# A change to a kernel

A Trainium2 kernel in raw Bass for eight cores. Each change is traced through the code before it is run; then its result is given, and at the end why.

## The inputs

From the reference program:

~~~python
kernel_name = 'mk_prb_d1_jaxref_1024_49d7ec'
~~~

The reference program's inputs, by name, type and shape, before any split over the cores:

~~~text
L0_attn_x: float32 [8, 2048, 1024]
L0_attn_norm_w: float32 [1024]
L0_attn_v_w: float32 [1024, 1024]
L0_attn_v_b: float32 [1024]
L0_attn_mx_w: float32 [3200, 1024]
L0_attn_mx_b: float32 [3200]
L0_attn_h_w: float32 [1024, 1024]
L0_attn_h_b: float32 [1024]
L0_attn_gamma: float32 [2, 128]
L0_attn_beta: float32 [2, 128]
L0_attn_alpha_rb: float32 [1, 128]
L0_attn_beta_rb: float32 [1, 128]
L0_attn_xproj_w: float32 [96, 1024]
L0_attn_dt_w: float32 [1024, 64]
L0_attn_dt_b: float32 [1024]
L0_attn_A_log: float32 [1024, 16]
L0_attn_D_p: float32 [1024]
L0_ffn_gate_w: float32 [1024, 64]
L0_ffn_shared_gate_w: float32 [1024, 1]
L0_ffn_shared_gate_up_w: float32 [1024, 4096]
L0_ffn_shared_down_w: float32 [2048, 1024]
L0_ffn_expert_gate_up_w: float32 [64, 1024, 1024]
L0_ffn_expert_down_w: float32 [64, 512, 1024]
~~~

## The kernel

This version passes the check below. Parts that the changes do not touch are left out, as marked.

~~~python
import numpy as np
import ml_dtypes
import concourse.bass as bass
import concourse.mybir as mybir
from concourse.bass import IndirectOffsetOnAxis
from concourse.bass_utils import run_bass_kernel_spmd
from contextlib import ExitStack
F32 = mybir.dt.float32
BF16 = mybir.dt.bfloat16
U32 = mybir.dt.uint32
AF = mybir.ActivationFunctionType
OP = mybir.AluOpType
AX = mybir.AxisListType
NCORES = 8
B, L, D = 8, 2048, 1024
# ... lines 16 to 18 left out
E = 64
CAP = 512
# ... lines 21 to 25 left out
NO = L // 128
DROP = 65536.0
def _host_arrays(inputs):
# ... lines 29 to 47 left out
    be = np.asarray(inputs["L0_attn_beta_rb"], f32).reshape(ZDIM)
# ... lines 49 to 54 left out
    a["sel"] = np.tile(np.eye(32, dtype=f32), (3, 1)).astype(ml_dtypes.bfloat16)
# ... lines 56 to 67 left out
    a["identity"] = np.eye(128, dtype=f32)
    a["identity_bf"] = np.eye(128, dtype=ml_dtypes.bfloat16)
    a["ones_f"] = np.ones((128, 128), f32)
# ... lines 71 to 77 stand in the diff
    ang = np.arange(L, dtype=np.float64)[:, None] * freqs[None, :]
    a["cos2"] = asc(np.concatenate([np.cos(ang).T, np.cos(ang).T], 0).astype(f32))
    a["sin2"] = asc(np.concatenate([-np.sin(ang).T, np.sin(ang).T], 0).astype(f32))
    return a
class Region:
    def __init__(self, tensor, start, words):
        self.t, self.off, self.end = tensor, start, start + words
    def raw(self, words):
        a = self.t[:, self.off:self.off + words]
        self.off += (words + 15) & ~15
        assert self.off <= self.end, (self.off, self.end)
        return a
    def f32(self, *shape):
        a = self.raw(int(np.prod(shape)))
        return a.rearrange("p (a c) -> p a c", a=shape[0]) if len(shape) == 2 else a
    def u32(self, *shape):
        return self.raw(int(np.prod(shape))).bitcast(U32)
    def bf(self, *shape):
        n = int(np.prod(shape))
        a = self.raw((n + 1) // 2).bitcast(BF16)[:, :n]
        return a.rearrange("p (a c) -> p a c", a=shape[0]) if len(shape) == 2 else a
def build_program():
# ... lines 100 to 103 left out
    def S(name):
        if name not in sem_table:
            sem_table[name] = spare.pop(0) if spare else stk.enter_context(nc.semaphore(name))
        return sem_table[name]
    din = {}
    def dram_in(name, shape, dt=F32):
        din[name] = nc.dram_tensor(name, list(shape), dt, kind="ExternalInput").ap()
        return din[name]
    x_own = dram_in("x_own", (L, D))
    for i in range(NCORES):
        dram_in(f"xr{i}", (1024, 2048))
    for nm, shp in [
# ... lines 116 to 121 left out
        ("gate_w", (128, 8 * E)), ("sg_w", (128, 8)), ("sgu_w", (16 * 128, 8 * 256)), ("sdown_w", (ISH, D)),
# ... lines 123 to 135 stand in the diff
    xn_own_d = dram_t("xn_own_d", (L, D), BF16)
    xn2T_d = dram_t("xn2T_d", (D, L))
    base_d = dram_t("base_d", (L, D))
    rT_d = dram_t("rT_d", (D, L))
    mxT_d = dram_t("mxT_d", (D, L), BF16)
    v_d = dram_t("v_d", (L, D), BF16)
    gtab_d = dram_t("gtab_d", (E * CAP, 1), U32)
    out_all = dram_t("out_all", (E * CAP, D), BF16)
    L_d = dram_t("L_d", (D, L))
    psum = stk.enter_context(nc.psum_tensor("psum", [128, 4096], F32))
    pb = [psum[:, i * 512:(i + 1) * 512] for i in range(8)]
    AR = 50688
    ar = stk.enter_context(nc.sbuf_tensor("ar", [128, AR], F32))
    def small(name, shape, dt=F32):
        return stk.enter_context(nc.sbuf_tensor(name, list(shape), dt))
    consts = []
# ... lines 152 to 155 left out
    c_ident = const("identity", (128, 128))
# ... lines 157 to 176 left out
    norm_w = const("norm_w", (128, 8))
# ... lines 178 to 180 left out
    s_rstd = s_rs[:, 0:NO]
    s_s2 = s_rs[:, NO:2 * NO]
    s_rp1 = s_rs[:, 2 * NO:3 * NO]
    s_nmr = small("s_nmr", (128, NO))
    s_qg = small("s_qg", (128, 1))
    s_qb = small("s_qb", (128, 1))
    s_gx = small("s_gx", (128, NO * 8), U32)
# ... lines 188 to 191 left out
    A = Region(ar, 0, AR - 1024)
    s_onesf = A.f32(128)
    s_onesb = c_onesb[:, :]
    s_tri = A.bf(128)
    s_before = A.bf(7, 128)
    s_gate = A.f32(8, E)
    s_gwc = A.bf(8, E)
    s_sgw = A.bf(8)
# ... lines 200 to 203 left out
    s_xnT = A.bf(8, L)
    at_x2T = A.off
    s_x2T = A.bf(8, L)
    at_xc = A.off
    s_xc = [A.f32(8, 512) for _ in range(2)]
    at_x2c = A.off
    s_x2c = A.f32(8, 512)
    at_vw = A.off
    s_vw = A.bf(8, D)
# ... lines 213 to 225 stand in the diff
    s_dg = [A.f32(128) for _ in range(6)]
    s_m8 = A.f32(8, 8)
    s_m8o = A.f32(NO, 8)
    s_ixo = A.u32(NO * 8)
# ... lines 230 to 232 left out
    s_masko = A.bf(NO, E)
    s_bse = A.f32(E)
    s_e512 = A.f32(E)
    s_pf = s_rep
    s_V = Region(ar, at_xnb, NO * E).f32(NO, E)
# ... lines 238 to 240 left out
    s_e8 = Region(ar, at_dg + 512, NO * 8).f32(NO, 8)
    s_ws = A.f32(NO)
    s_sg = A.f32(NO)
# ... lines 244 to 249 stand in the diff
    s_sdw = o.bf(16, D)
    o = Region(ar, at_x2c, 4096)
    s_wgu = [o.bf(8, 256) for _ in range(4)]
# ... lines 253 to 275 stand in the diff
    turn = {}
    for what, i in SEQ:
        if what in ("XP", "V", "UP", "DN"):
# ... lines 279 to 285 left out
    with nc.Block() as block:
# ... lines 287 to 289 left out
        def store_ln(s, i):
# ... lines 291 to 313 stand in the diff
            s.dma_start(out=s_before, in_=din["before"].rearrange("p (b c) -> p b c", b=7)).then_inc(S("const_in"), 16)
# ... lines 315 to 332 stand in the diff
                    if i >= 2:
                        s.wait_ge(S("pair_free"), turn["DN", i - 2] + 1)
                    s.dma_start(out=s_xb[i % 2], in_=x_own[i * 128:(i + 1) * 128, :]).then_inc(S(f"xb_in{i % 2}"), 16)
                    if i >= 1:
                        store_dn(s, i - 1)
            store_dn(s, NO - 1)
# ... lines 339 to 344 stand in the diff
        def _(g):
            g.dma_start(out=s_xt[0], in_=din["xr0"][0:128, :].rearrange("p (c t) -> p c t", c=8)).then_inc(S("xt_in0"), 16)
            g.dma_start(out=w_xp, in_=din["xproj_wT"].rearrange("(hc p) f -> p hc f", p=128)).then_inc(S("w_in"), 16)
# ... lines 348 to 357 stand in the diff
                if what == "R":
                    while loaded < min(64, 4 * i + 8):
                        if loaded >= 4:
                            g.wait_ge(S("r_pe"), loaded - 3)
                        b, q = divmod(loaded, 8)
# ... lines 363 to 374 stand in the diff
                elif what == "UP":
                    hf, f, sd = i
                    if hf == 0 and f == 0 and sd == 0:
                        g.wait_ge(S("v_pe"), NO)
                        g.wait_ge(S("xp_pe"), NXP)
                        g.dma_start(out=s_sdw, in_=din["sdown_w"].rearrange("(c p) d -> p c d", p=128)).then_inc(S("sdw_in"), 16)
                    u = 16 * hf + f + 3
                    if sd == 1 and 4 <= u < 32:
# ... lines 383 to 397 stand in the diff
            for h in range(8):
                mm = t.matmul(pb[6][:, 0:E], s_onesf, s_gate[:, h, :], start=(h == 0), stop=(h == 7))
            mm.then_inc(S("gm_pe"), 1)
# ... lines 401 to 425 stand in the diff
                        count_pe(t, i - 1)
                elif what == "XP":
                    n = turn[what, i]
# ... lines 429 to 436 stand in the diff
                    for h in range(8):
# ... lines 438 to 447 stand in the diff
                    t.wait_ge(S("xp_act"), i + 1)
                    for q in range(4):
                        n = turn[what, (i, q)]
                        free_pair(t, n)
                        for m in range(2):
                            mm = t.matmul(PAIR[n % 2][m][:, :], w_dt[0:64, 2 * q + m, :], s_dtin[0:64, i * 512:(i + 1) * 512],
                                          start=True, stop=True)
                        mm.then_inc(S("dt_pe"), 1)
# ... lines 456 to 467 left out
                elif what == "UP":
# ... lines 469 to 475 left out
                    for m in range(2):
                        for h in range(8):
                            mm = t.matmul(PAIR[n % 2][m][:, :], s_wgu[u % 4][:, h, m * 128:(m + 1) * 128], s_xnT[:, h, cols],
                                          start=(h == 0), stop=(h == 7))
                    mm.then_inc(S("up_pe"), 1)
                elif what == "DN":
# ... lines 482 to 486 left out
                    for d in range(2):
                        for f in range(16):
                            mm = t.matmul(PAIR[n % 2][d][:, :], s_act[:, f, (i % 8) * 128:(i % 8 + 1) * 128],
                                          s_sdw[:, f, d * 512:(d + 1) * 512], start=(f == 0), stop=(f == 15))
# ... lines 491 to 509 stand in the diff
                if what == "ST":
                    a.wait_ge(S("rr_dve"), i + 1)
                    c4 = slice(4 * i, 4 * i + 4)
                    a.activation(s_rs[:, 0:2 * NO].rearrange("p (a c) -> p a c", a=2)[:, :, c4], s_rr[:, :, c4], AF.Sqrt).then_inc(S("sq_act"), 1)
# ... lines 514 to 536 stand in the diff
                    a.wait_ge(S("xp_pe"), i + 1)
# ... lines 538 to 544 stand in the diff
                    for q in range(4):
# ... lines 546 to 549 left out
                        for m in range(2):
                            g8 = 2 * q + m
                            op = a.activation(s_xc[i % 2][:, g8, :], PAIR[n % 2][m][:, :], AF.Sigmoid, scale=-1.0,
                                              bias=s_ndtb[:, g8:g8 + 1])
# ... lines 554 to 571 left out
                elif what == "UP":
# ... lines 573 to 578 stand in the diff
                elif what == "DN":
                    a.wait_ge(S(f"xb_in{i % 2}"), 16 * (i // 2 + 1))
                    a.activation(s_xb[i % 2], s_xb[i % 2], AF.Identity, bias=s_nmr[:, i:i + 1],
                                 scale=s_rp1[:, i:i + 1]).then_inc(S("xb_act"), 1)
                elif what == "FW":
                    a.wait_ge(S("nb_dve"), 1)
                    for k in range(NO):
                        op = a.activation(s_e8[:, k, :], s_m8o[:, k, :], AF.Exp, bias=s_nb[:, k:k + 1],
                                          scale=s_rstd[:, k:k + 1], accum_out=s_ws[:, k:k + 1])
# ... lines 588 to 592 left out
        def _(v):
            chain = S("dve_chain")
            n = 0
            v.wait_ge(S("const_in"), 16 * NC)
            v.tensor_scalar(s_ndtb[:, :], dt_b[:, :], -1.0, None, OP.mult).then_inc(S("ndtb"), 1)
            v.tensor_scalar(s_qg[:, :], g0[:, :], sc128, None, OP.mult)
            v.tensor_scalar(s_qb[:, :], b0[:, :], sc128, None, OP.mult)
            v.tensor_scalar(s_e512, c_iota64[:, :], 512.0, None, OP.mult)
            v.wait_ge(S("gm_pe"), 1)
            v.scalar_tensor_tensor(s_gwc, pb[6][:, 0:E].unsqueeze(1).broadcast_to([128, 8, E]), -1.0 / D, s_gate,
                                   OP.mult, OP.add).then_inc(S("gwc"), 1)
# ... lines 604 to 612 stand in the diff
                        n += 1
                    v.wait_ge(chain, n)
                    c4 = slice(4 * i, 4 * i + 4)
                    mean = s_mv[:, c4, 0]
                    var = s_mv[:, c4, 1]
                    v.tensor_scalar(s_tmp[:, c4], var, EPS, None, OP.add).then_inc(chain, 1)
# ... lines 619 to 626 left out
                    v.tensor_scalar(s_tmp[:, c4], s_tmp[:, c4], EPS, None, OP.add).then_inc(chain, 1)
# ... lines 628 to 631 left out
                    v.tensor_scalar(s_rp1[:, c4], s_rstd[:, c4], 1.0, None, OP.add).then_inc(chain, 1)
# ... lines 633 to 656 stand in the diff
                    for j in range(8):
                        v.max(m8[:, j, :], pl[:, j * E:(j + 1) * E]).then_inc(chain, 1)
                    n += 8
                    v.wait_ge(chain, n)
                    for j in range(8):
                        v.match_replace(s_rep[:, j * E:(j + 1) * E], m8[:, j, :], pl[:, j * E:(j + 1) * E], -3e38).then_inc(chain, 1)
# ... lines 663 to 703 left out
                elif what == "DN":
# ... lines 705 to 707 left out
                    if i == 0:
                        v.wait_ge(S("sg_act"), 1)
                    if i >= 2:
                        v.wait_ge(S(f"bo_out{i % 2}"), 16 * (i // 2))
                    for d in range(2):
                        cols = slice(d * 512, (d + 1) * 512)
                        op = v.scalar_tensor_tensor(s_bo[i % 2][:, cols], PAIR[nn % 2][d][:, :], s_sg[:, i:i + 1],
# ... lines 715 to 744 stand in the diff
                        q = 8 * i + j
                        if j >= 2:
                            v.wait_ge(chain, n - 1)
                        v.scalar_tensor_tensor(s_sc[j % 2], c_iota64[:, :], s_ixf[:, q:q + 1], s_V[:, i, :],
                                               OP.is_equal, OP.mult, accum_out=s_slot[:, q:q + 1]).then_inc(chain, 1)
                        n += 1
                    v.wait_ge(chain, n)
                    v.tensor_copy(s_gx[:, 8 * i:8 * i + 8], s_slot[:, 8 * i:8 * i + 8]).then_inc(S("gx"), 1)
                elif what == "FW":
# ... lines 754 to 761 left out
                    v.scalar_tensor_tensor(s_w8[:, :], s_slot, DROP, s_e8.rearrange("p k j -> p (k j)"),
                                           OP.is_lt, OP.mult).then_inc(chain, 1)
                    n += 1
    A = Region(ar, 0, AR - 1024)
# ... lines 766 to 769 left out
    s_xB = A.f32(1024)
# ... lines 771 to 778 stand in the diff
    s_eact = [A.bf(4, 512) for _ in range(2)]
# ... lines 780 to 785 stand in the diff
    PB, PC = psum[:, 0:1024], psum[:, 1024:2048]
    PG, PU, PT, PO = pb[4], pb[5], pb[6], pb[7]
    def scan_step(r):
        ph, q = divmod(r, 64)
        nn, g = divmod(q, 4)
        gh, c2 = divmod(ph, 2)
        return ph, c2, nn, g, (4 * gh + g) * NST + nn
    with nc.Block() as block:
        def load_uL(s, ph):
            gh, c2 = divmod(ph, 2)
            cols = slice(c2 * 1024, (c2 + 1) * 1024)
# ... lines 797 to 904 left out
        def _(s):
            for sem in of_first:
                s.sem_clear(sem)
            for half in range(2):
                if half:
                    s.wait_ge(S("gt_pe"), half)
                s.dma_start(out=s_gtraw, in_=gtab_d[half * 16384:(half + 1) * 16384, :].rearrange(
                    "(g i) x -> g (i x)", g=128)).then_inc(S("gt_in"), 16)
# ... lines 913 to 918 stand in the diff
            for q in range(2):
# ... lines 920 to 924 left out
            gather(g, last, 0)
            for ex in range(E):
                if ex + 1 < E:
                    gather(g, last, ex + 1)
# ... lines 929 to 934 stand in the diff
                t.wait_ge(S("gt_in"), 16 * (half + 1))
                if half:
                    t.wait_ge(S("gt_sb"), half)
                t.transpose(PT[:, 0:128], s_gtraw.bitcast(F32), c_ident[:, :]).then_inc(S("gt_pe"), 1)
# ... lines 939 to 1000 left out
        def _(v):
# ... lines 1002 to 1004 left out
            for r in range(NU):
# ... lines 1006 to 1032 left out
                v.tensor_tensor(s_hy, s_hh, PC, OP.mult).then_inc(S("scan_hy"), 1)
# ... lines 1034 to 1036 left out
                    v.wait_ge(S("scan_cry"), 64 * (ph // 2 + 1))
# ... lines 1038 to 1064 stand in the diff
    s_xh = [A.f32(512) for _ in range(2)]
# ... lines 1066 to 1069 left out
    s_snm = A.f32(NO)
# ... lines 1071 to 1089 stand in the diff
    PU, PH, PC, PT = pb[4], pb[5], pb[6], pb[7]
# ... lines 1091 to 1095 left out
    for G in range(5):
# ... lines 1097 to 1105 left out
    with nc.Block() as block:
        def load_g(s, G):
            s.dma_start(out=s_mxT[0], in_=mxT_d.rearrange("(g p) t -> p g t", p=128)[
                :, :, G * 512:(G + 1) * 512]).then_inc(S("mxg_in"), 16)
        def store(s, q):
            i, d = divmod(q, 2)
            s.wait_ge(S("fin"), q + 1)
            s.dma_start(out=y_out[i * 128:(i + 1) * 128, d * 512:(d + 1) * 512], in_=s_o[q % 2]).then_inc(S(f"y_out{q % 2}"), 16)
# ... lines 1114 to 1121 stand in the diff
            s.dma_start(out=s_bs[1][0:1, :], in_=din["hb_row"][:, 512:1024]).then_inc(S("brow_in"), 16)
            for cc in range(4):
                if cc:
                    s.wait_ge(S("rot"), 4 * cc)
                s.dma_start(out=s_csn, in_=din["cos2"][:, cc * 512:(cc + 1) * 512]).then_inc(S("cs_in"), 16)
                s.dma_start(out=s_sn2, in_=din["sin2"][:, cc * 512:(cc + 1) * 512]).then_inc(S("cs_in"), 16)
# ... lines 1128 to 1134 left out
            for what, i in ORDER:
# ... lines 1136 to 1147 left out
                elif what == "UH":
                    if i == 0:
                        s.wait_ge(S("b3_in"), 48)
                    for d in range(2):
# ... lines 1152 to 1154 left out
                        cols = slice(d * 512, (d + 1) * 512)
# ... lines 1156 to 1164 left out
                s.wait_ge(S(f"y_out{p}"), 16 * 16)
# ... lines 1166 to 1173 stand in the diff
            last = g.to_reg(E * CAP - 1)
            g.wait_ge(S("p1_pe"), NP1)
            for q in range(3):
                g.memset(s_crow[q], 0.0).then_inc(S("crow_zero"), 1)
# ... lines 1178 to 1426 left out
        before = np.zeros((128, 7, 128), ml_dtypes.bfloat16)
# ... lines 1428 to 1434 left out
~~~

## The check

Each version is built for the chip and then run in the instruction-level simulator with its race detector on. The run must end, and the outputs must be finite and agree with the reference within bounds. A version can fail by a data race, a semaphore race, a deadlock, NaN or inf, wrong values, a read of memory that it has not written, or a refusal by the build. The simulator fills memory that was never written with NaN and refuses most reads of bytes that still belong to an earlier tile.

## Change 1, to the kernel above

~~~diff
--- before.py
+++ after.py
@@ -71,7 +71,8 @@
     a["ones_bf"] = np.ones((128, 128), ml_dtypes.bfloat16)
     a["tri_excl_bf"] = np.triu(np.ones((128, 128), f32), 1).astype(ml_dtypes.bfloat16)
     a["diagmask_bf"] = np.triu(np.full((128, 128), -1e30, f32), 1).astype(ml_dtypes.bfloat16)
-    a["tokid"] = (np.arange(NO)[None, :] * 128 + np.arange(128)[:, None]).astype(np.uint32)
+    a["iota_bf"] = np.broadcast_to(np.arange(32, dtype=f32), (128, 32)).astype(ml_dtypes.bfloat16)
+    a["row1"] = np.arange(1, 129, dtype=f32).reshape(128, 1)
     a["iota64_row"] = np.broadcast_to(np.arange(64, dtype=f32), (128, 64)).copy()
     half = ZDIM // 2
     freqs = np.exp(np.arange(half, dtype=np.float64) * (-np.log(10000.0) / half))
@@ -123,13 +124,12 @@
         ("egu_w", (E, D, 2 * IEXP)), ("edown_w", (E, IEXP, D)),
         ("identity", (128, 128)), ("ones_f", (128, 128)),
         ("iota64_row", (128, 64)), ("mxb_row", (1, MXF)), ("hb_row", (1, D)),
-        ("cos2", (128, L)), ("sin2", (128, L)), ("cpool", (128, 8)),
+        ("cos2", (128, L)), ("sin2", (128, L)), ("cpool", (128, 8)), ("row1", (128, 1)),
     ]:
         dram_in(nm, shp)
     for nm, shp in [("tri_excl_bf", (128, 128)), ("ones_bf", (128, 128)), ("identity_bf", (128, 128)), ("diagmask_bf", (128, 128)),
-                    ("before", (128, 7 * 128)), ("sel", (96, 32))]:
+                    ("before", (128, 7 * 128)), ("iota_bf", (128, 32)), ("sel", (96, 32))]:
         dram_in(nm, shp, BF16)
-    dram_in("tokid", (128, NO), U32)
     y_out = nc.dram_tensor("y", [L, D], F32, kind="ExternalOutput").ap()
     def dram_t(name, shape, dt=F32):
         return nc.dram_tensor(name, list(shape), dt).ap()
@@ -213,13 +213,14 @@
     s_xt = [A.bf(8, 256) for _ in range(4)]
     at_xn = A.off
     s_xn = [A.f32(D) for _ in range(3)]
-    s_xn += [Region(ar, at_vw + q * D, D).f32(D) for q in range(4)]
+    s_xn += [Region(ar, at_xc + q * D, D).f32(D) for q in range(8)]
+    NX = len(s_xn)
     at_xnb = A.off
     s_xnb = [A.bf(D) for _ in range(2)]
     s_bn = [A.f32(2, 6) for _ in range(2)]
     s_mv = A.f32(NO, 2)
-    s_tok = A.u32(NO)
-    s_none = A.u32(E * CAP // 128)
+    s_row1 = A.f32(1)
+    s_iotab = A.bf(32)
     s_rr = A.f32(2, NO)
     s_tmp = A.f32(NO)
     at_dg = A.off
@@ -244,6 +245,15 @@
     s_bcs = [A.f32(512) for _ in range(2)]
     s_vo = [a.bitcast(BF16) for a in s_bcs]
     s_s1 = [Region(ar, at_dg, 512).f32(512), s_gate.rearrange("p h e -> p (h e)")]
+    o = Region(ar, at_xn, 3072)
+    s_oh = []
+    for _ in range(2):
+        s_oh.append((o.bf(32, 16), o.bf(32, 32), o.bf(32, 32), o.bf(32, 16)))
+    s_tab = Region(ar, at_xn + 256, 1024).f32(1024)
+    o = Region(ar, at_xn, 2048)
+    s_rnd, s_hif = [o.f32(NO, E) for _ in range(2)]
+    s_hi = Region(ar, at_dg, 512).bf(NO, E)
+    s_lo = s_gate.rearrange("p h e -> p (h e)").bitcast(BF16).rearrange("p (k e) -> p k e", k=NO)
     o = Region(ar, at_xc, 8192)
     s_act = o.bf(16, 1024)
     o = Region(ar, at_x2T, 8192)
@@ -253,23 +263,23 @@
     o = Region(ar, at_vw, 4096)
     s_xb = [o.f32(D) for _ in range(2)]
     s_bo = [o.f32(D) for _ in range(2)]
-    late = [(s_onesf, "ones_f"), (s_tri, "tri_excl_bf"), (s_tok, "tokid")]
+    late = [(s_onesf, "ones_f"), (s_tri, "tri_excl_bf"), (s_row1, "row1"), (s_iotab, "iota_bf")]
     NC = len(consts) + len(late) + 2
     SEQ = []
     SEQ += [("ST", 0), ("ST", 1), ("LN", 0), ("R", 0), ("ST", 2), ("LN", 1), ("R", 1), ("ST", 3), ("LN", 2), ("LN", 3)]
-    SEQ += [("XP", tc) for tc in range(4)] + [("G", 0)]
+    SEQ += [("P", 0)] + [("XP", tc) for tc in range(4)] + [("G", 0)]
     main = []
     for tc in range(4):
         main += [("DT", tc)] + [("V", 4 * tc + i) for i in range(4)]
     for hf in range(2):
         main += [("UP", (hf, f, s)) for f in range(16) for s in range(2)]
         main += [("DN", 8 * hf + k) for k in range(8)]
-    side = [("R", g) for g in range(2, 16)] + [("FB", 0)] + [("F", k) for k in range(NO)] + [("FW", 0)]
-    due = [3 * (g + 1) for g in range(14)] + [44] + [46 + k for k in range(NO)] + [64]
+    side = [(3 * (g + 1), ("R", g + 2)) for g in range(14)] + [(44, ("FB", 0))] + [(46 + k, ("F", k)) for k in range(NO)]
+    side += [(1 + n // 2, ("T", divmod(n, NO))) for n in range(2 * NO)] + [(64, ("FW", 0))]
+    side.sort(key=lambda d: d[0])
     for i, m in enumerate(main):
-        while side and due[0] <= i:
-            SEQ.append(side.pop(0))
-            due.pop(0)
+        while side and side[0][0] <= i:
+            SEQ.append(side.pop(0)[1])
         SEQ.append(m)
     assert not side
     PAIR = [(pb[1], pb[2]), (pb[3], pb[4])]
@@ -291,23 +301,23 @@
             cols = slice(i * 512, (i + 1) * 512)
             s.wait_ge(S("x2_dve"), 8 * (i + 1))
             s.dma_start(out=xn2T_d.rearrange("(h p) t -> p h t", p=128)[:, :, cols], in_=s_x2c).then_inc(S("x2_out"), 16)
-            if i < 2:
-                s.wait_ge(S("xnT_act"), i + 1)
-                for h in range(2):
-                    s.dma_start(out=s_xc[i][:, :, h * 256:(h + 1) * 256],
-                                in_=din["xr0"][(2 * (i + 2) + h) * 128:(2 * (i + 2) + h + 1) * 128, :].rearrange(
-                                    "p (c t) -> p c t", c=8)).then_inc(S(f"xc_in{i}"), 16)
+        def load_x(s, i):
+            for k in range(4 * i, 4 * i + 4):
+                if k >= NX:
+                    s.wait_ge(S("ln_pe"), 8 * ((k - NX) // 4 + 1))
+                s.dma_start(out=s_xn[k % NX], in_=x_own[k * 128:(k + 1) * 128, :]).then_inc(S(f"x_in{k % NX}"), 16)
         def store_dn(s, k):
             s.wait_ge(S("pair_free"), turn["DN", k] + 1)
             s.dma_start(out=base_d[k * 128:(k + 1) * 128, :], in_=s_bo[k % 2]).then_inc(S(f"bo_out{k % 2}"), 16)
         def count_pe(t, i):
             t.wait_ge(S("r_mask"), i + 1)
             if i == 2:
-                t.wait_ge(S("x2_dve"), 32)
+                t.wait_ge(S("sg_act"), 1)
             t.matmul(pb[0][:, :], s_before[:, i // 2 - 1, :], s_mask[i % 2], start=(i == 2), stop=(i == 15)).then_inc(S("cnt_pe"), 1)
         @block.sync
         def _(s):
-            for tt, src in consts:
+            load_x(s, 0)
+            for tt, src in consts[0::2]:
                 s.dma_start(out=tt[:, :], in_=src).then_inc(S("const_in"), 16)
             for tt, nm in late:
                 s.dma_start(out=tt, in_=din[nm]).then_inc(S("const_in"), 16)
@@ -315,18 +325,17 @@
             s.dma_start(out=s_gate, in_=din["gate_w"].rearrange("p (h e) -> p h e", h=8)).then_inc(S("const_in"), 16)
             for what, i in SEQ:
                 if what == "ST":
-                    for k in range(4 * i, 4 * i + 4):
-                        if k >= 7:
-                            s.wait_ge(S("xn_act"), k - 6)
-                        s.dma_start(out=s_xn[k % 7], in_=x_own[k * 128:(k + 1) * 128, :]).then_inc(S(f"x_in{k % 7}"), 16)
-                    if i == 0:
-                        for q in range(2):
-                            for h in range(2):
-                                s.dma_start(out=s_xc[q][:, :, h * 256:(h + 1) * 256],
-                                            in_=din["xr0"][(2 * q + h) * 128:(2 * q + h + 1) * 128, :].rearrange(
-                                                "p (c t) -> p c t", c=8)).then_inc(S(f"xc_in{q}"), 16)
+                    if i:
+                        load_x(s, i)
                 elif what == "LN":
                     store_ln(s, i)
+                elif what == "T" and i[1] == NO - 1:
+                    h = i[0]
+                    s.wait_ge(S("tab_dve"), h + 1)
+                    for e in range(8):
+                        s.dma_start(out=gtab_d.rearrange("(g e p i) x -> e p g (i x)", g=8, e=8, p=16)[e][:, 4 * h:4 * h + 4, :],
+                                    in_=s_tab.bitcast(U32).rearrange("p (g c) -> p g c", g=4)[
+                                        e * 16:(e + 1) * 16, :, e * 32:(e + 1) * 32]).then_inc(S("tab_out"), 16)
                 elif what == "DN":
                     if i == 0:
                         s.wait_ge(S("v_pe"), NO)
@@ -339,6 +348,7 @@
             for p in range(2):
                 s.wait_ge(S(f"bo_out{p}"), 16 * 8)
             s.wait_ge(S("x2_out"), 16 * 4)
+            s.wait_ge(S("tab_out"), 16 * 16)
             for p in range(2):
                 s.wait_ge(S(f"xno_out{p}"), 16 * 8)
         @block.gpsimd
@@ -348,10 +358,6 @@
             g.dma_start(out=w_dt[0:64], in_=din["dt_wT"].rearrange("r (c f) -> r c f", c=8)).then_inc(S("w_in"), 16)
             g.dma_start(out=s_sgw, in_=din["sg_w"]).then_inc(S("w_in"), 16)
             g.dma_start(out=w_vb[0:1], in_=din["v_b"]).then_inc(S("w_in"), 16)
-            last = g.to_reg(E * CAP - 1)
-            g.memset(s_none, L).then_inc(S("none_set"), 1)
-            g.wait_ge(S("none_set"), 1)
-            g.dma_start(out=gtab_d.rearrange("(p i) x -> p (i x)", p=128), in_=s_none).then_inc(S("none_out"), 16)
             g.wait_ge(S("const_in"), 16 * NC)
             loaded = 1
             for n, (what, i) in enumerate(SEQ):
@@ -363,12 +369,14 @@
                         g.dma_start(out=s_xt[loaded % 4], in_=din[f"xr{b}"][q * 128:(q + 1) * 128, :].rearrange(
                             "p (c t) -> p c t", c=8)).then_inc(S(f"xt_in{loaded % 4}"), 16)
                         loaded += 1
-                elif what == "LN" and i == 3:
-                    g.wait_ge(S("xn_act"), NO)
-                    g.dma_start(out=s_vw, in_=din["v_wT"].rearrange("(c p) d -> p c d", p=128)).then_inc(S("vw_in"), 16)
+                elif what == "LN":
+                    g.wait_ge(S("x2_dve"), 8 * (i + 1))
+                    g.tensor_copy(s_x2T[:, :, i * 512:(i + 1) * 512], s_x2c).then_inc(S("x2T_set"), 1)
+                    if i == 0:
+                        g.dma_start(out=s_vw, in_=din["v_wT"].rearrange("(c p) d -> p c d", p=128)).then_inc(S("vw_in"), 16)
                 elif what == "DT" and i == 0:
                     g.wait_ge(S("x2_out"), 16 * 4)
-                    g.wait_ge(S("x2_act"), 4)
+                    g.wait_ge(S("x2T_set"), 4)
                     for u in range(4):
                         g.dma_start(out=s_wgu[u], in_=din["sgu_w"][u * 128:(u + 1) * 128, :].rearrange(
                             "p (c f) -> p c f", c=8)).then_inc(S(f"wgu_in{u}"), 16)
@@ -383,15 +391,6 @@
                         g.wait_ge(S("up_pe"), 2 * (u - 3))
                         g.dma_start(out=s_wgu[u % 4], in_=din["sgu_w"][(u % 16) * 128:(u % 16 + 1) * 128, :].rearrange(
                             "p (c f) -> p c f", c=8)).then_inc(S(f"wgu_in{u % 4}"), 16)
-                elif what == "F":
-                    g.wait_ge(S("gx"), i + 1)
-                    if i == 0:
-                        g.wait_ge(S("none_out"), 16)
-                    for j in range(8):
-                        g.indirect_dma_start(gtab_d, IndirectOffsetOnAxis(s_gx[:, 8 * i + j:8 * i + j + 1], 0),
-                                             s_tok[:, i:i + 1], None, bounds_check=last,
-                                             oob_is_err=False).then_inc(S("gtab_out"), 16)
-            g.wait_ge(S("gtab_out"), 128 * NO)
         @block.tensor
         def _(t):
             t.wait_ge(S("const_in"), 16 * NC)
@@ -401,25 +400,35 @@
             for what, i in SEQ:
                 if what == "ST":
                     if i >= 2:
-                        t.wait_ge(S("x2_dve"), 8 * (i - 1))
-                    for k in range(4):
-                        for m in range(3):
-                            n = 12 * i + 3 * k + m
-                            t.wait_ge(S("dg_act"), n + 1)
-                            t.matmul(pb[3 * (i % 2) + m][:, k * 128:(k + 1) * 128], s_onesf, s_dg[n % 6],
-                                     start=True, stop=True).then_inc(S("bc_pe"), 1)
+                        t.wait_ge(S("s2_act"), i - 1)
+                    for k in range(4 * i, 4 * i + 4):
+                        t.wait_ge(S("dg_act"), k + 1)
+                        t.matmul(pb[5 * (i % 2)][:, (k % 4) * 128:(k % 4 + 1) * 128], s_onesf, s_dg[k % 6],
+                                 start=True, stop=True).then_inc(S("bc_pe"), 1)
+                elif what == "LN":
+                    t.wait_ge(S("xn_act"), 4 * (i + 1))
+                    for h in range(8):
+                        n = 8 * i + h
+                        if n >= 4:
+                            t.wait_ge(S("x2_dve"), n - 3)
+                        for k in range(4):
+                            mm = t.transpose(pb[1 + n % 4][:, k * 128:(k + 1) * 128],
+                                             s_xn[(4 * i + k) % NX][:, h * 128:(h + 1) * 128], c_ident[:, :])
+                        mm.then_inc(S("ln_pe"), 1)
                 elif what == "R":
                     if i < 2:
                         t.wait_ge(S("gwc"), 1)
                     else:
-                        t.wait_ge(S("r_mask"), i - 1)
+                        t.wait_ge(S("r_mask"), i)
+                    if i == 1:
+                        t.wait_ge(S("r_mask"), 1)
                     for q in range(4):
                         c = 4 * i + q
                         t.wait_ge(S(f"xt_in{c % 4}"), 16 * (c // 4 + 1))
                         for sub in range(2):
                             j = 2 * q + sub
                             for h in range(8):
-                                mm = t.matmul(pb[6 + i % 2][:, j * E:(j + 1) * E], s_xt[c % 4][:, h, sub * 128:(sub + 1) * 128],
+                                mm = t.matmul(pb[7][:, j * E:(j + 1) * E], s_xt[c % 4][:, h, sub * 128:(sub + 1) * 128],
                                               s_gwc[:, h, :], start=(h == 0), stop=(h == 7))
                         mm.then_inc(S("r_pe"), 1)
                     if i >= 3:
@@ -429,8 +438,9 @@
                     if i == 0:
                         t.wait_ge(S("w_in"), 16 * 4)
                         t.wait_ge(S("x2_dve"), 32)
+                        t.wait_ge(S("xnT_act"), 32)
                     free_pair(t, n)
-                    t.wait_ge(S("x2_act"), i + 1)
+                    t.wait_ge(S("x2T_set"), i + 1)
                     a, b = PAIR[n % 2]
                     for h in range(8):
                         t.matmul(a[0:64, :], w_xp[:, h, 0:64], s_x2T[:, h, i * 512:(i + 1) * 512], start=(h == 0), stop=(h == 7))
@@ -438,10 +448,11 @@
                         mm = t.matmul(b[0:96, :], w_xp[:, h, 64:160], s_x2T[:, h, i * 512:(i + 1) * 512], start=(h == 0), stop=(h == 7))
                     mm.then_inc(S("xp_pe"), 1)
                 elif what == "G":
-                    t.wait_ge(S("xnT_act"), 4)
+                    t.wait_ge(S("xnT_act"), 32)
+                    t.wait_ge(S("x2_dve"), 32)
                     for k in range(NO):
                         for h in range(8):
-                            mm = t.matmul(pb[5][:, k:k + 1], s_xnT[:, h, k * 128:(k + 1) * 128], s_sgw[:, h:h + 1],
+                            mm = t.matmul(pb[0][:, k:k + 1], s_xnT[:, h, k * 128:(k + 1) * 128], s_sgw[:, h:h + 1],
                                           start=(h == 0), stop=(h == 7))
                     mm.then_inc(S("g_pe"), 1)
                 elif what == "DT":
@@ -491,19 +502,40 @@
                     mm.then_inc(S("dn_pe"), 1)
                 elif what == "FB":
                     count_pe(t, 15)
+                elif what == "P":
+                    t.wait_ge(S("r_mask"), 2)
+                    t.wait_ge(S("x2_dve"), 32)
                     for k in range(NO):
-                        if k == 0:
-                            t.wait_ge(S("sg_act"), 1)
-                        if k == 8:
-                            t.wait_ge(S("base_dve"), 1)
-                        out = pb[5 if k < 8 else 0][:, (k % 8) * E:(k % 8 + 1) * E]
+                        out = pb[5 + k // 8][:, (k % 8) * E:(k % 8 + 1) * E]
                         mm = t.matmul(out, s_tri, s_masko[:, k, :], start=True, stop=(k == 0))
                         for j in range(k):
                             mm = t.matmul(out, s_onesb, s_masko[:, j, :], start=False, stop=(j == k - 1))
                         if k % 8 == 7:
                             mm.then_inc(S("pos_pe"), 1)
+                elif what == "T":
+                    h, k = i
+                    n = NO * h + k
+                    hi, lo, lov, hik = s_oh[n % 2]
+                    t.wait_ge(S("oh_dve"), n + 1)
+                    if h and k == 0:
+                        t.wait_ge(S("tab_dve"), h)
+                    if k == 0:
+                        for b in range(2):
+                            t.matmul(pb[5 + b], hi[:, 0:8, :].rearrange("p e c -> p (e c)"), hik.rearrange("p e c -> p (e c)"),
+                                     start=True, stop=False)
+                    for g in range(4):
+                        out = psum[:, 2560 + g * 256:2560 + (g + 1) * 256]
+                        e8 = slice(8 * g, 8 * g + 8)
+                        mm = t.matmul(out, hi[:, e8, :].rearrange("p e c -> p (e c)"), lov[:, e8, :].rearrange("p e c -> p (e c)"),
+                                      start=False, stop=False)
+                        if k:
+                            mm = t.matmul(out, hik[:, e8, :].rearrange("p e c -> p (e c)"),
+                                          lo[:, e8, :].rearrange("p e c -> p (e c)"), start=False, stop=(k == NO - 1 and g % 2 == 1))
+                    mm.then_inc(S("tab_pe"), 1)
         @block.scalar
         def _(a):
+            for tt, src in consts[1::2]:
+                a.dma_start(out=tt[:, :], in_=src).then_inc(S("const_in"), 16)
             a.wait_ge(S("const_in"), 16 * NC)
             a.activation(s_expA[:, :], A_log[:, :], AF.Exp)
             for what, i in SEQ:
@@ -514,23 +546,27 @@
                     a.wait_ge(S("stat"), i + 1)
                     for k in range(4):
                         kt = 4 * i + k
-                        for m, st in enumerate((s_rstd, s_nmr, s_s2)):
-                            n = 3 * kt + m
-                            if n >= 6:
-                                a.wait_ge(S("bc_pe"), n - 5)
-                            a.activation(s_dg[n % 6], c_ident[:, :], AF.Identity, scale=st[:, kt:kt + 1]).then_inc(S("dg_act"), 1)
+                        if kt >= 6:
+                            a.wait_ge(S("bc_pe"), kt - 5)
+                        a.activation(s_dg[kt % 6], c_ident[:, :], AF.Identity, scale=s_s2[:, kt:kt + 1]).then_inc(S("dg_act"), 1)
                         if kt >= 2:
                             a.wait_ge(S(f"xno_out{kt % 2}"), 16 * (kt // 2))
-                        a.activation(s_xnb[kt % 2], s_xn[kt % 7], AF.Identity, bias=s_nmr[:, kt:kt + 1],
+                        a.activation(s_xnb[kt % 2], s_xn[kt % NX], AF.Identity, bias=s_nmr[:, kt:kt + 1],
+                                     scale=s_rstd[:, kt:kt + 1]).then_inc(S("xnb_act"), 1)
+                        a.wait_ge(S("xnb_act"), kt + 1)
+                        a.activation(s_xn[kt % NX], s_xn[kt % NX], AF.Identity, bias=s_nmr[:, kt:kt + 1],
                                      scale=s_rstd[:, kt:kt + 1]).then_inc(S("xn_act"), 1)
-                        a.wait_ge(S("xn_act"), kt + 1)
                         a.dma_start(out=xn_own_d[kt * 128:(kt + 1) * 128, :], in_=s_xnb[kt % 2]).then_inc(S(f"xno_out{kt % 2}"), 16)
                 elif what == "LN":
                     cols = slice(i * 512, (i + 1) * 512)
-                    a.wait_ge(S("xnT_dve"), i + 1)
-                    a.copy(s_xnT[:, :, cols], s_xc[i % 2]).then_inc(S("xnT_act"), 1)
-                    a.wait_ge(S("x2_dve"), 8 * (i + 1))
-                    a.copy(s_x2T[:, :, cols], s_x2c).then_inc(S("x2_act"), 1)
+                    a.wait_ge(S("bc_pe"), 4 * (i + 1))
+                    if i >= 2:
+                        a.wait_ge(S("x2_dve"), 8 * (i - 1))
+                    a.copy(s_bcs[i % 2], pb[5 * (i % 2)][:, :]).then_inc(S("s2_act"), 1)
+                    for h in range(8):
+                        n = 8 * i + h
+                        a.wait_ge(S("ln_pe"), n + 1)
+                        a.copy(s_xnT[:, h, cols], pb[1 + n % 4][:, :]).then_inc(S("xnT_act"), 1)
                 elif what == "XP":
                     n = turn[what, i]
                     pa = PAIR[n % 2][0]
@@ -538,7 +574,7 @@
                     a.copy(s_dtin[0:64, i * 512:(i + 1) * 512], pa[0:64, :]).then_inc(S("xp_act"), 1)
                 elif what == "G":
                     a.wait_ge(S("g_pe"), 1)
-                    a.activation(s_sg, pb[5][:, 0:NO], AF.Sigmoid).then_inc(S("sg_act"), 1)
+                    a.activation(s_sg, pb[0][:, 0:NO], AF.Sigmoid).then_inc(S("sg_act"), 1)
                 elif what == "DT":
                     if i == 0:
                         a.wait_ge(S("pair_free"), NXP)
@@ -573,6 +609,8 @@
                     n = turn[what, i]
                     u = UPN[i]
                     a.wait_ge(S("up_pe"), u + 1)
+                    if u == 0:
+                        a.wait_ge(S("tab_pe"), 2 * NO)
                     if u >= 2:
                         a.wait_ge(S("pair_free"), turn["UP", UPS[u - 2]] + 1)
                     a.activation(s_s1[u % 2], PAIR[n % 2][0][:, :], AF.Silu).then_inc(S("up_act"), 1)
@@ -604,9 +642,9 @@
             for what, i in SEQ:
                 if what == "ST":
                     for k in range(4 * i, 4 * i + 4):
-                        v.wait_ge(S(f"x_in{k % 7}"), 16 * (k // 7 + 1))
+                        v.wait_ge(S(f"x_in{k % NX}"), 16 * (k // NX + 1))
                         for m in range(2):
-                            v.bn_stats(s_bn[k % 2][:, m, :], s_xn[k % 7][:, m * 512:(m + 1) * 512]).then_inc(chain, 1)
+                            v.bn_stats(s_bn[k % 2][:, m, :], s_xn[k % NX][:, m * 512:(m + 1) * 512]).then_inc(chain, 1)
                         n += 2
                         v.wait_ge(chain, n)
                         v.bn_aggr(s_mv[:, k, :], s_bn[k % 2]).then_inc(chain, 1)
@@ -633,24 +671,17 @@
                     n += 1
                     v.scalar_tensor_tensor(s_nmr[:, c4], mean, -1.0, s_rstd[:, c4], OP.mult, OP.mult).then_inc(S("stat"), 1)
                 elif what == "LN":
-                    x = s_xc[i % 2]
-                    v.wait_ge(S(f"xc_in{i % 2}"), 32 * (i // 2 + 1))
-                    v.wait_ge(S("bc_pe"), 12 * (i + 1))
-                    bk = 3 * (i % 2)
-                    wide = [pb[bk + m][:, :].unsqueeze(1).broadcast_to([128, 8, 512]) for m in range(2)]
-                    v.tensor_tensor(x, x, wide[0], OP.mult).then_inc(chain, 1)
-                    n += 1
-                    v.wait_ge(chain, n)
-                    v.tensor_tensor(x, x, wide[1], OP.add).then_inc(S("xnT_dve"), 1)
-                    v.wait_ge(S("xnT_dve"), i + 1)
+                    v.wait_ge(S("s2_act"), i + 1)
                     if i:
                         v.wait_ge(S("x2_out"), 16 * i)
-                        v.wait_ge(S("x2_act"), i)
+                        v.wait_ge(S("x2T_set"), i)
                     for h in range(8):
-                        v.scalar_tensor_tensor(s_x2c[:, h, :], x[:, h, :], norm_w[:, h:h + 1], pb[bk + 2][:, :],
+                        n8 = 8 * i + h
+                        v.wait_ge(S("xnT_act"), n8 + 1)
+                        v.scalar_tensor_tensor(s_x2c[:, h, :], pb[1 + n8 % 4][:, :], norm_w[:, h:h + 1], s_bcs[i % 2],
                                                OP.mult, OP.mult).then_inc(S("x2_dve"), 1)
                 elif what == "R":
-                    pl = pb[6 + i % 2]
+                    pl = pb[7]
                     m8 = s_m8 if i >= 2 else s_m8o[:, 8 * i:8 * i + 8, :]
                     mask = s_mask[i % 2] if i >= 2 else s_masko[:, 8 * i:8 * i + 8, :]
                     v.wait_ge(S("r_pe"), 4 * (i + 1))
@@ -715,30 +746,80 @@
                                                     s_xb[i % 2][:, cols], OP.mult, OP.add)
                     op.then_inc(S("pair_free"), 1)
                 elif what == "FB":
-                    for p in range(2):
-                        v.wait_ge(S(f"xno_out{p}"), 16 * 8)
                     v.wait_ge(S("cnt_pe"), 14)
                     v.reduce_sum(s_bse, pb[0][:, :].rearrange("p (j e) -> p e j", j=8), AX.X).then_inc(S("base_dve"), 1)
                     v.tensor_copy(s_ixf, s_ixo).then_inc(chain, 1)
                     n += 1
                     v.wait_ge(S("base_dve"), 1)
                     for b in range(2):
-                        pos = pb[5 if b == 0 else 0][:, :].rearrange("p (j e) -> p j e", j=8)
                         pf = s_pf.rearrange("p (j e) -> p j e", j=8)
                         V = s_V[:, 8 * b:8 * b + 8, :]
-                        v.wait_ge(S("pos_pe"), b + 1)
                         v.wait_ge(chain, n)
-                        v.tensor_tensor(pf, pos, s_bse.unsqueeze(1).broadcast_to([128, 8, E]), OP.add).then_inc(chain, 1)
+                        v.tensor_tensor(pf, V, s_bse.unsqueeze(1).broadcast_to([128, 8, E]), OP.add).then_inc(chain, 1)
                         n += 1
                         v.wait_ge(chain, n)
                         v.tensor_scalar(pf, pf, float(CAP), DROP, OP.is_ge, OP.mult).then_inc(chain, 1)
                         n += 1
                         v.wait_ge(chain, n)
-                        v.tensor_tensor(pf, pf, pos, OP.add).then_inc(chain, 1)
+                        v.tensor_tensor(V, pf, V, OP.add).then_inc(chain, 1)
                         n += 1
                         v.wait_ge(chain, n)
-                        v.tensor_tensor(V, pf, s_e512.unsqueeze(1).broadcast_to([128, 8, E]), OP.add).then_inc(chain, 1)
+                        v.tensor_tensor(V, V, s_e512.unsqueeze(1).broadcast_to([128, 8, E]), OP.add).then_inc(chain, 1)
                         n += 1
+                elif what == "P":
+                    for p in range(2):
+                        v.wait_ge(S(f"xno_out{p}"), 16 * 8)
+                    for b in range(2):
+                        v.wait_ge(S("pos_pe"), b + 1)
+                        v.tensor_copy(s_V[:, 8 * b:8 * b + 8, :], pb[5 + b].rearrange("p (j e) -> p j e", j=8)).then_inc(chain, 1)
+                    n += 2
+                    v.wait_ge(S("xn_act"), NO)
+                    v.wait_ge(chain, n)
+                    v.tensor_scalar(s_rnd, s_V, -15.5, 1.0 / 32.0, OP.add, OP.mult).then_inc(chain, 1)
+                    n += 1
+                    v.wait_ge(chain, n)
+                    v.tensor_scalar(s_rnd, s_rnd, 12582912.0, None, OP.add).then_inc(chain, 1)
+                    n += 1
+                    v.wait_ge(chain, n)
+                    v.tensor_scalar(s_hif, s_rnd, -12582912.0, None, OP.add).then_inc(chain, 1)
+                    n += 1
+                    v.wait_ge(chain, n)
+                    v.scalar_tensor_tensor(s_lo, s_hif, -32.0, s_V, OP.mult, OP.add).then_inc(chain, 1)
+                    v.tensor_scalar(s_rnd, s_masko, -100.0, 100.0, OP.mult, OP.add).then_inc(chain, 1)
+                    n += 2
+                    v.wait_ge(chain, n)
+                    v.tensor_tensor(s_hi, s_hif, s_rnd, OP.add).then_inc(chain, 1)
+                    n += 1
+                    v.wait_ge(chain, n)
+                elif what == "T":
+                    h, k = i
+                    q = NO * h + k
+                    hi, lo, lov, hik = s_oh[q % 2]
+                    e32 = slice(32 * h, 32 * h + 32)
+                    if q >= 2:
+                        v.wait_ge(S("tab_pe"), q - 1)
+                    if h and k == 0:
+                        v.wait_ge(S("tab_out"), 16 * 8)
+                    v.tensor_tensor(hi, s_hi[:, k, e32].unsqueeze(2).broadcast_to([128, 32, 16]),
+                                    s_iotab[:, 0:16].unsqueeze(1).broadcast_to([128, 32, 16]), OP.is_equal).then_inc(chain, 1)
+                    v.tensor_tensor(lo, s_lo[:, k, e32].unsqueeze(2).broadcast_to([128, 32, 32]),
+                                    s_iotab[:, 0:32].unsqueeze(1).broadcast_to([128, 32, 32]), OP.is_equal).then_inc(chain, 1)
+                    n += 2
+                    v.wait_ge(chain, n)
+                    v.tensor_scalar(hik, hi, 128.0 * k, None, OP.mult).then_inc(chain, 1)
+                    n += 1
+                    v.wait_ge(chain, n)
+                    v.tensor_scalar(lov, lo, s_row1[:, 0:1], None, OP.mult).then_inc(S("oh_dve"), 1)
+                    if k == NO - 1:
+                        tb = psum[:, 2560:3584]
+                        v.wait_ge(S("tab_pe"), q + 1)
+                        v.tensor_scalar(s_tab, tb, 0.0, float(L + 1), OP.is_equal, OP.mult).then_inc(chain, 1)
+                        n += 1
+                        v.wait_ge(chain, n)
+                        v.scalar_tensor_tensor(s_tab, tb, -1.0, s_tab, OP.add, OP.add).then_inc(chain, 1)
+                        n += 1
+                        v.wait_ge(chain, n)
+                        v.tensor_copy(s_tab.bitcast(U32), s_tab).then_inc(S("tab_dve"), 1)
                 elif what == "F":
                     v.wait_ge(chain, n)
                     for j in range(8):
@@ -771,8 +852,10 @@
     s_hh = A.f32(1024)
     s_hy = A.f32(1024)
     s_mxo = A.bf(1024)
+    at_wg = A.off
     s_wg = [A.bf(8, 1024) for _ in range(3)]
     s_wd = [A.bf(4, 1024) for _ in range(2)]
+    at_braw = A.off
     s_braw = [A.bf(4, 1024) for _ in range(2)]
     s_bufT = [A.bf(8, 512) for _ in range(2)]
     s_es1 = [A.f32(512) for _ in range(2)]
@@ -780,6 +863,9 @@
     s_eout = [A.bf(1024) for _ in range(3)]
     s_gtraw = A.u32(128)
     s_gtT = A.u32(256)
+    w_r = Region(ar, at_wg + 4096, 4096).bf(8, 1024)
+    w_z = Region(ar, at_wg + 8192, 512).bf(8, 128)
+    s_mxT = [Region(ar, at_braw, 2048).bf(8, 512), Region(ar, at_wg + 8704, 2048).bf(8, 512)]
     NU = 4 * E
     of_first = [sem for name, sem in sem_table.items()
                 if name.rstrip("0123") not in ("xt_in", "w_in", "vw_in", "wgu_in", "sdw_in", "gtab_out", "none_out")]
@@ -913,6 +999,14 @@
             load_uL(s, 0)
             for ph in range(1, 4):
                 load_uL(s, ph)
+            mxv = mxT_d.rearrange("(g p) t -> p g t", p=128)
+            s.wait_ge(S("mx_out"), 16 * 12)
+            for tc in range(2):
+                if tc == 0:
+                    s.wait_ge(S("et_pe"), 4 * (E - 1))
+                else:
+                    s.wait_ge(S("eg_pe"), 8 * (E - 1))
+                s.dma_start(out=s_mxT[tc], in_=mxv[:, :, tc * 512:(tc + 1) * 512]).then_inc(S(f"mxT_in{tc}"), 16)
         @block.gpsimd
         def _(g):
             last = g.to_reg(L - 1)
@@ -929,6 +1023,10 @@
                 if 2 <= ex + 1 < E:
                     load_wg(g, ex + 1)
                 load_wd(g, ex)
+            mw = din["mx_wT"].rearrange("(c p) f -> p c f", p=128)
+            g.wait_ge(S("eg_pe"), 8 * (E - 1))
+            g.dma_start(out=w_z, in_=mw[:, :, D:D + 128]).then_inc(S("wz_in"), 16)
+            g.dma_start(out=w_r, in_=mw[:, :, D + 128:2 * D + 128]).then_inc(S("wr_in"), 16)
         @block.tensor
         def _(t):
             for half in range(2):
@@ -1038,27 +1136,27 @@
                 v.wait_ge(S("scan_hy"), r + 1)
                 v.tensor_tensor(s_ya[:, g, :], s_ya[:, g, :], s_hy, OP.add).then_inc(S("scan_ya"), 1)
             gated(v, NU - 1)
-    A = Region(ar, 0, AR)
+    A = Region(ar, 0, at_wg + 4096)
     w_u = A.bf(8, 1024)
     w_hx = A.bf(8, 1024)
     w_h = A.bf(8, 1024)
-    s_mxT = [A.bf(8, 512)]
     s_vv = A.bf(16, 1024)
     s_qT = A.bf(L)
     s_kT = A.bf(L)
     s_aT = A.bf(L)
-    s_bT = A.bf(L)
-    s_rp = [A.f32(512) for _ in range(3)]
-    s_b3 = A.bf(2 * D)
+    s_crow = [Region(ar, at_wg + 4096 + 2048 * q, 2048).bf(4, 1024) for q in range(3)]
+    A = Region(ar, at_wg + 10752, at_braw - at_wg - 10752)
     at_at = A.off
     s_at = A.bf(16, 512)
+    s_rp = [A.f32(512) for _ in range(3)]
+    A = Region(ar, at_braw + 2048, AR - at_braw - 2048)
+    s_bT = A.bf(L)
+    s_b3 = A.bf(2 * D)
     at_p32 = A.off
     s_p32 = A.f32(L)
     s_pbf = A.bf(L)
     at_hro = A.off
     s_hro = A.bf(8, 512)
-    at_crow = A.off
-    s_crow = [A.bf(4, 1024) for _ in range(3)]
     s_wdg = A.bf(8, 128)
     s_bs = [A.f32(512) for _ in range(2)]
     at_xh = A.off
@@ -1071,19 +1169,15 @@
     s_sum = A.f32(NO)
     s_rsm = A.f32(NO)
     o = Region(ar, at_at, 4096)
-    s_mxT.append(o.bf(8, 512))
     s_rst = [o.f32(512) for _ in range(3)]
     s_z1 = o.f32(512)
     o = Region(ar, at_p32, 2048)
     s_csn = o.f32(512)
     s_sn2 = o.f32(512)
     s_t1b = o.f32(512)
-    o = Region(ar, at_crow, 6144)
-    w_z = o.bf(8, 128)
-    w_r = o.bf(8, 1024)
     s_brow = Region(ar, at_hro, 2 * D).f32(2 * D)
     s_bhi = Region(ar, at_xh, 3 * D).bf(3, 2 * D)
-    for name in ["wz_in", "wr_in", "wu_in", "crow_in0", "crow_in1", "crow_in2"]:
+    for name in ["wu_in", "crow_in0", "crow_in1", "crow_in2"]:
         S(name)
     spare += of_first
     SB = psum[:, 0:2048]
@@ -1114,8 +1208,6 @@
         @block.sync
         def _(s):
             mxv = mxT_d.rearrange("(g p) t -> p g t", p=128)
-            for tc in range(2):
-                s.dma_start(out=s_mxT[tc], in_=mxv[:, :, tc * 512:(tc + 1) * 512]).then_inc(S(f"mxT_in{tc}"), 16)
             s.dma_start(out=s_brow[0:1, 0:D], in_=din["mxb_row"][:, 0:D]).then_inc(S("brow_in"), 16)
             s.dma_start(out=s_brow[0:1, D:2 * D], in_=din["mxb_row"][:, 2 * D + 128:3 * D + 128]).then_inc(S("brow_in"), 16)
             s.dma_start(out=s_bs[0][0:1, :], in_=din["hb_row"][:, 0:512]).then_inc(S("brow_in"), 16)
@@ -1166,8 +1258,6 @@
         @block.gpsimd
         def _(g):
             mw = din["mx_wT"].rearrange("(c p) f -> p c f", p=128)
-            g.dma_start(out=w_z, in_=mw[:, :, D:D + 128]).then_inc(S("wz_in"), 16)
-            g.dma_start(out=w_r, in_=mw[:, :, D + 128:2 * D + 128]).then_inc(S("wr_in"), 16)
             g.dma_start(out=w_u, in_=mw[:, :, 0:D]).then_inc(S("wu_in"), 16)
             g.dma_start(out=w_hx, in_=mw[:, :, 2 * D + 128:3 * D + 128]).then_inc(S("wu_in"), 16)
             g.dma_start(out=w_h, in_=din["h_wT"].rearrange("(c p) d -> p c d", p=128)).then_inc(S("wu_in"), 16)
~~~

### Trace

1. Hunks in order.
- Host: `tokid` goes; `iota_bf` and `row1` come. Declarations follow.
- Phase-1 layout: `s_xn` grows to 11 slots (3 at `at_xn`, 8 over `s_xc`); `s_tok`/`s_none` become `s_row1`/`s_iotab`; `s_oh`, `s_tab`, `s_rnd`, `s_hif` alias `at_xn`; `s_hi` aliases `s_dg`; `s_lo` aliases `s_gate`.
- SEQ: P before XP, 32 T entries in the main part.
- Sync: `load_x`, table stores on `tab_out`; half of consts go to the scalar queue.
- GPSIMD: copies `s_x2T`; the scatter is gone.
- PE: one broadcast per token tile, LN transposes into pb[1..4], R on pb[7], G on pb[0], P and T on pb[5], pb[6].
- Scalar: in-place normalize, `s_bcs` copies, `UP` gate. Vector: LN, P, T, FB.
- Phase 2 prefetches `w_z`, `w_r`, `s_mxT`; phase 3 relays its map.

2. Loads. `k >= NX` first holds at k=11 (ST 2): `ln_pe` 8, so LN 0 has read slot 0. For k=12..14 the value is 8, for k=15 it is 16 (slot 4 held tile 4, of LN 1). Sync passes LN 1 before ST 3. `x_in{k % NX}` uses `k // NX + 1`: tile 11 waits 32 on `x_in0`. `NC` counts both halves of `consts`, four `late` entries and 2. Consistent.

3. Scalar ST. `xnb_act` is waited at kt+1 before `s_xn` is rewritten in place, and the DMA out of `s_xnb` follows that wait. `dg_act` kt+1 and `bc_pe` kt-5 match six slots: kt=6 waits 1, kt=15 waits 10. Bank 0 is rewritten at ST 2 after `s2_act` 1. Scalar reaches LN 0 before ST 2, so no cycle.

4. LN banks. For n=0..3 no wait; n=4 waits `x2_dve` 1, n=31 waits 28. The vector read of bank 1+n%4 follows `xnT_act` n8+1, so scalar, vector and PE never meet in one bank, which the PSUM page of the Trainium skill requires. The vector instruction has one PSUM input (`pb`) and `s_bcs` in SBUF, which is legal. `s_bcs[i % 2]` waits `x2_dve` 8*(i-1). `s_x2c` is rewritten after `x2_out` 16*i and `x2T_set` i. The Pool copy is SBUF to SBUF, so legal.

5. Is there a cycle through Pool? LN 1 on vector needs `x2T_set` 1, issued after `x2_dve` 8. Pool's R 0 then loads chunks 1..7, with waits up to `r_pe` 4, which PE's R 0 supplies before LN 1. R 1 waits `r_pe` up to 8, supplied before LN 2. No cycle.

6. R on one bank. i=1 waits `r_mask` 1; i=2 waits 2; i=15 waits 15: each follows the previous group's mask. Before, the same semaphore freed the bank two groups later. The vector lines after `match_replace` are left out; the printed ones read `pl` ahead of the mask. No fault shows.

7. P. pb[5] was last read by scalar's `s_bcs` copy in LN 3; `x2_dve` 32 covers it. pb[6] held the gate mean, read before `gwc`. `s_masko` is complete at `r_mask` 2. `s_V` lies over `s_xnb`; both `xno_out` waits of 128 precede its write. `s_rnd`/`s_hif` overwrite `s_xn` slots 0 and 1; vector LN 3 waited for `xnT_act` 32, hence `ln_pe` 32. `s_hi` over `s_dg` follows `s2_act` 4, hence `bc_pe` 16. Each vector dependency among P's arithmetic steps has a chain wait; the Vector page of the Trainium skill warns that a same-engine read-after-write is not safe by itself.

8. Arithmetic. (V-15.5)/32 is -0.484 at V=0, 0.484 at 31, 0.516 at 32, so the addition of 12582912 rounds to floor(V/32). `s_lo` is V-32*hi, 0..31. An unmasked entry gets hi+100, and V>=512 gives hi>=16: neither matches iota 0..15. All values are below 256 and exact in bf16. `lov` holds 1..128 and `hik` 128*k up to 1920, exact too. The sum is token+1. After subtracting 1 an empty slot becomes L+1-1 = 2048, the old `s_none` value.
Does the table now contain tokens that the global base drops? Yes, since `s_bse` joins only in FB. Their `s_V` still carries DROP, and `OP.is_lt` zeroes the weight, so the surplus expert rows have no effect on the weighted result. Closed.

9. T PSUM. At k=0 `hik` is zero, and the start matmul writes 512 zero columns in each bank, setting the bits over the whole bank. Later matmuls with start=False add, in accord with the skill's accumulation rule. Groups 0,1 are in pb[5], 2,3 in pb[6]. Half 1 starts after `tab_dve` 1, hence after the vector reads. T 0's `oh_dve` follows P's PSUM reads.

10. T buffers. Each one-hot set is 256+512+512+256=1536 words; two make 3072. Vector at q>=2 waits `tab_pe` q-1: the set's previous matmuls are done. `oh_dve` follows a chain wait that includes `hik`. `s_tab` covers words 256..1280 of set 0; it is written after `tab_pe` 16, and q=16 waits `tab_out` 128 before rewriting that set. Half 1 ends likewise; sync waits 256 at the end.
The DRAM index is g*4096+e*512+p*32+i, with expert 8g+e and g from 4h to 4h+3 in half h; diagonal blocks are 16 partitions by 32 columns. All 32768 slots are written.

11. Could some older alias of `at_xn` still be live during T? Left-out lines 230-232 and 238-240 may use it; no printed line does. This remains open.

12. UP. The T due values are 1..16, while UP begins at main index 20. Scalar's wait `tab_pe` 32 at u=0 therefore has all producers ahead, and protects `s_hi` and `s_lo` from `s_s1`. count_pe's first start on pb[0] waits `sg_act` 1. FB updates `s_V` in place with chain waits; its second pass waits n again. The removed scatter takes `gtab_out`, `none_out` and their waits with it.

13. Phase-2 prefetch. `s_wg` has three slots of 4096 words. `w_r` fills slot 1 (expert 61), `w_z` and `s_mxT[1]` slot 2 (expert 62); expert 63 uses slot 0. `s_mxT[0]` is `s_braw[0]`, the slot of expert 62. `eg_pe` 504 and `et_pe` 252 are right if each expert adds 8 and 4; those lines are left out.
`mx_out` 192 should mean three of four scan phases: columns 0..1023 come from ph 0 and 2, and ph 3 writes others. With one `s_mxo`, stores would have to be serial, so a partial fourth-phase count should not stand in; the store lines are left out. The new lines are the tail of sync and Pool, so they block nothing behind them.

14. Phase-3 map. `s_crow` is at_wg+4096..10240, over `w_r`, `w_z` and part of `s_mxT[1]`; the memset waits `p1_pe` NP1. The middle region is 16384-10752=5632 words, and 4096+1536 fills it exactly. The first region needs 23552 words, so at_wg>=19456. The words from at_wg through `s_gtT` are 29568, which allows at_wg up to 20096 if the region ends at AR-1024. The full total cannot be formed. `s_mxT[0]` stays reserved below at_braw+2048 for `load_g`.

15. Forecast. No printed line yields a failure. The riskiest new access is the reuse of `at_xn` by one-hots and `s_tab`, closed by the `tab_pe` and `tab_out` waits. What remains is an unseen alias of `at_xn`, a count of `eg_pe`/`et_pe`, the left-out `mx_out` store lines, or step 14's space total. The expected outcome is a pass.

Verdict before the run: it passes the check (chance of passing: 76 in 100).

### Result

The version passed the check.

## Why change 1 passed

A near version failed with a semaphore race:

~~~text
SemaphoreRace: DVE (I-5047) waits for semaphore $100 x_in0 >= 48, which can be met by SP (I-66) (incremented it to 48) and also by SP (I-68) (incremented it to 64): on hardware the wait may pass after either.
~~~

From that version to this one:

~~~diff
--- before.py
+++ after.py
@@ -306,5 +306,5 @@
                 if k >= NX:
                     s.wait_ge(S("ln_pe"), 8 * ((k - NX) // 4 + 1))
-                s.dma_start(out=s_xn[k % NX], in_=x_own[k * 128:(k + 1) * 128, :]).then_inc(S(f"x_in{k % 2}"), 16)
+                s.dma_start(out=s_xn[k % NX], in_=x_own[k * 128:(k + 1) * 128, :]).then_inc(S(f"x_in{k % NX}"), 16)
         def store_dn(s, k):
             s.wait_ge(S("pair_free"), turn["DN", k] + 1)
@@ -411,5 +411,4 @@
                         n = 8 * i + h
                         if n >= 4:
-                            t.wait_ge(S("xnT_act"), n - 3)
                             t.wait_ge(S("x2_dve"), n - 3)
                         for k in range(4):
@@ -644,5 +643,5 @@
                 if what == "ST":
                     for k in range(4 * i, 4 * i + 4):
-                        v.wait_ge(S(f"x_in{k % 2}"), 16 * (k // 2 + 1))
+                        v.wait_ge(S(f"x_in{k % NX}"), 16 * (k // NX + 1))
                         for m in range(2):
                             v.bn_stats(s_bn[k % 2][:, m, :], s_xn[k % NX][:, m * 512:(m + 1) * 512]).then_inc(chain, 1)
@@ -679,5 +678,5 @@
                     for h in range(8):
                         n8 = 8 * i + h
-                        v.wait_ge(S("ln_pe"), n8 + 1)
+                        v.wait_ge(S("xnT_act"), n8 + 1)
                         v.scalar_tensor_tensor(s_x2c[:, h, :], pb[1 + n8 % 4][:, :], norm_w[:, h:h + 1], s_bcs[i % 2],
                                                OP.mult, OP.mult).then_inc(S("x2_dve"), 1)
~~~

The easiest place to break was the load of token tiles. `load_x` issues several DMAs ahead of the vector engine, and the Trainium skill's DMA page says that two DMAs in flight on one semaphore can satisfy a wait before the earlier one has landed; it asks for one semaphore per in-flight slot.

The version keeps that rule with `.then_inc(S(f"x_in{k % NX}"), 16)` and `v.wait_ge(S(f"x_in{k % NX}"), 16 * (k // NX + 1))`. With NX = 11, a semaphore's second load is tile k + 11, and for k >= NX it waits `ln_pe`. For tile 11 that is 8: LN 0's transposes follow `xn_act` 4, which follows the vector statistics of tile 0, so the wait for 16 is already over.

The near version used `x_in{k % 2}` over the same 11 slots. The message names a wait `x_in0 >= 48`. By the formula `16 * (k // 2 + 1)` that is tile 4, raised to 48 by its own load and to 64 by tile 6's, with no wait between those loads since both are below NX.

The other differing lines hand each LN bank from scalar to vector: `v.wait_ge(S("xnT_act"), n8 + 1)` in place of `ln_pe`, so that `x2_dve` now implies the copy and PE's own wait on `xnT_act` is dropped. The message does not concern them; without the vector's wait the copy and the vector read could likely meet in one bank (no run shown tests this alone).

On a chip. No chip run of this version is shown, and a pass in the simulator leaves that open.

The trace in hindsight. The forecast was right. Step 2 decided it in part: it recounted `x_in` for 11 slots but tested slot reuse, without stating why an increment that a wait does not count cannot stand in for one that it counts. Step 4 found the scalar-to-vector handover that the near version lacked.

Step 13 says "`mx_out` 192 should mean three of four scan phases" and rested on unseen store lines, and its `eg_pe` and `et_pe` counts on other left-out lines; step 11's alias doubt and step 14's space total were also open. The pass settles these for the simulator and the build only.

To carry over. When a change lengthens a DMA prefetch ring, check that the semaphores are indexed by the same slot count as the buffers, and that a slot's next load is ordered after the wait on its previous one, or after the increments which that wait counted.
